# A change to a kernel

A Trainium2 kernel in raw Bass. Each change is traced through the code before it is run; then its result is given, and at the end why.

## The inputs

The reference program's inputs, by name, type and shape:

~~~text
x: float32 [6250, 128]
src: int32 [100000]
dst: int32 [100000]
edge_attr_32: float32 [100000, 32]
edge_weight: float32 [100000]
L0_gnn_W1: float32 [128, 128]
L0_gnn_b1: float32 [128]
L0_gnn_W2: float32 [128, 1]
L0_gnn_b2: float32 [1]
L0_gnn_W4: float32 [128, 128]
L0_gnn_b4: float32 [128]
L1_gnn_W0: float32 [128, 128]
L1_gnn_b0: float32 [128]
L1_gnn_W1: float32 [128, 128]
L1_gnn_b1: float32 [128]
L1_gnn_attention: float32 [2, 4, 32]
L1_gnn_scale: float32 [2, 4, 32]
L1_gnn_offset: float32 [2, 4, 32]
L2_gnn_Wq: float32 [128, 128]
L2_gnn_bq: float32 [128]
L2_gnn_Wk: float32 [128, 128]
L2_gnn_bk: float32 [128]
L2_gnn_Wv: float32 [128, 128]
L2_gnn_bv: float32 [128]
L2_gnn_We: float32 [32, 8]
L2_gnn_be: float32 [8]
L2_gnn_Wo: float32 [128, 128]
L2_gnn_bo: float32 [128]
L2_gnn_ln1_g: float32 [128]
L2_gnn_ln1_b: float32 [128]
L2_gnn_W1: float32 [128, 512]
L2_gnn_b1: float32 [512]
L2_gnn_W2: float32 [512, 128]
L2_gnn_b2: float32 [128]
L2_gnn_ln2_g: float32 [128]
L2_gnn_ln2_b: float32 [128]
L3_gnn_W1: float32 [128, 128]
L3_gnn_a_src1: float32 [4, 32]
L3_gnn_a_dst1: float32 [4, 32]
L3_gnn_b1: float32 [128]
L3_gnn_W2: float32 [128, 128]
L3_gnn_a_src2: float32 [4, 32]
L3_gnn_a_dst2: float32 [4, 32]
L3_gnn_b2: float32 [128]
~~~

## The kernel

This version passes the check below. Parts that the changes do not touch are left out, as marked.

~~~python
import concourse.bass as bass
from concourse import mybir
from contextlib import ExitStack
F32 = mybir.dt.float32
I32 = mybir.dt.int32
BF16 = mybir.dt.bfloat16
ALU = mybir.AluOpType
ACT = mybir.ActivationFunctionType
AX = mybir.AxisListType
N = 6250
E = 100000
D = 128
P = 128
CH = 784
EP = P * CH
B = 14
NG = CH // B
IT = NG // 2
NB = 49
NP = NB * P
KB = 7
KG = NB // KB
# ... lines 23 to 29 left out
ROW = 132
ITEM = 138
TURN = {0: 0, 2: 1, 3: 2, 4: 3}
# ... lines 33 to 35 left out
GW = [256, 136, 264, 136, 136]
VO = [128, 0, 128, 0, 0]
SW = [129, 136, 144, 136, 136]
ZW = [ROW, ROW, ROW, 4, 4]
GMAX, SMAX = max(GW), max(SW)
BIAS = ["L0_gnn_b1", "L0_gnn_W2", "L0_gnn_b4", "L1_gnn_b0", "L1_gnn_b1", "att", "scale0", "scale1",
# ... lines 42 to 45 left out
    def __init__(self, sem, start=0):
        self.sem, self.count = sem, start
    def add(self, by=1):
# ... lines 49 to 51 left out
def build(nc, a, out):
    with ExitStack() as ctx:
        def sb(name, shape, dt=F32):
            return ctx.enter_context(nc.sbuf_tensor(name, shape, dt))
        def sem(name):
            return ctx.enter_context(nc.semaphore(name))
        def dram(name, shape, dt=F32):
            return nc.dram_tensor(name, shape, dt, kind="Internal").ap()
        table = {p: dram(f"table{p}", [NP, GW[p]]) for p in TURN}
# ... lines 61 to 71 left out
        rows = sb("rows", [P, 2 * B * GMAX])
# ... lines 73 to 76 left out
        X = sb("X", [P, NB, D])
        aux = sb("aux", [P, NB, 136])
        src = sb("src", [P, CH + 2 * B], I32)
        cont = sb("cont", [P, CH])
        digits = sb("digits", [P, CH])
# ... lines 82 to 85 left out
        bias = sb("bias", [P, len(BIAS), D])
        ident = sb("ident", [P, P])
# ... lines 88 to 90 left out
        bias3f = sb("bias3f", [P, 2 * D], BF16)
        lncol = sb("lncol", [P, 2])
        chains = [sb(f"chain{k}", [P, P]) for k in range(2)]
# ... lines 94 to 97 left out
        W1 = sb("W1", [P, 4 * D])
        W2 = sb("W2", [P, 4, D])
# ... lines 100 to 115 left out
        small = sb("small", [P, 12, 56])
# ... lines 117 to 127 left out
        xT = rows[:, o:o + KB * P]
# ... lines 129 to 133 left out
        x1s = [t2, rows[:, o:o + KB * P].rearrange("p (b d) -> p b d", d=P)]
# ... lines 135 to 142 left out
        halves = small[:, 7, 0:KB * 6].rearrange("p (b k) -> p b k", k=6)
        spreadv = small[:, 8, 0:KB * 2].rearrange("p (b k) -> p b k", k=2)
# ... lines 145 to 172 left out
        scr = ebuf[:, o + 506:o + 506 + NB]
        endf = ebuf[:, o + 556:o + 556 + NB]
        highi = dflat[:, 0:CH].bitcast(I32)
        highf = dflat[:, CH:2 * CH]
        lowf = dflat[:, 2 * CH:3 * CH]
# ... lines 178 to 183 stand in the diff
        dhotH = [hot_turned(rows, ntile + s * (B * NB // 2), NB) for s in range(2)]
        o = ntile + B * NB
        dlowb = rows[:, o:o + CH // 2].bitcast(BF16)
        dhighb = rows[:, o + CH // 2:o + CH].bitcast(BF16)
        o += CH
        dcnt = rows[:, o:o + NB]
        dincl = rows[:, o + 64:o + 64 + NB]
        begf = rows[:, o + 128:o + 128 + NB]
        dends = rows[:, o + 192:o + 192 + NB]
        dhas = rows[:, o + 256:o + 256 + NB]
        dscr = rows[:, o + 320:o + 320 + NB]
        tA, tB = dflat[:, 0:P], dflat[:, P:2 * P]
# ... lines 196 to 204 stand in the diff
        same = [hot(rows, ntile + s * ntile // 2, P) for s in range(2)]
        hotH = [hot_turned(rows, 2 * ntile + s * (B * NB // 2), NB) for s in range(2)]
        o = 2 * ntile + B * NB
        picked = rows[:, o:o + B * NB].rearrange("p (b w) -> p b w", w=NB)
# ... lines 209 to 215 left out
        srows = [rows[:, k * (B + 1) * ITEM:(k + 1) * (B + 1) * ITEM].rearrange("p (b k) -> p b k", k=ITEM) for k in range(3)]
        attrT = rows[:, 3 * (B + 1) * ITEM:3 * (B + 1) * ITEM + 512]
        exqs = [rows[:, 6760 + k * 64:6760 + k * 64 + 4 * (B + 1)] for k in range(2)]
# ... lines 219 to 228 left out
        chain_gate = rows[:, 5120:5120 + (B + 1) * 132]
# ... lines 230 to 244 left out
        mm256 = psMf[:, 0:KB * 256].rearrange("p (b d) -> p b d", d=256)
        mmX = psX[:, 0:KB * D].rearrange("p (b d) -> p b d", d=D)
# ... lines 247 to 324 left out
        dve_step = sem("dve_step")
# ... lines 326 to 354 left out
        n_norm = sem("n_norm")
        n_evict = sem("n_evict")
        n_open = sem("n_open")
        bias3_ready = sem("bias3_ready")
# ... lines 359 to 365 stand in the diff
        head_ready = sem("head_ready")
        proj_read = sem("proj_read")
        x1_ready = sem("x1_ready")
        y_ready = sem("y_ready")
        n_x = sem("n_x")
        n_t = sem("n_t")
        n_kept = sem("n_kept")
        n_xT = sem("n_xT")
        n_mm = sem("n_mm")
        n_stage = sem("n_stage")
# ... lines 376 to 379 left out
        tab_saved = sem("tab_saved")
# ... lines 381 to 385 left out
        def bb(name):
            return BIAS.index(name)
        def grp(it):
            return bass.ds(it * KB, KB)
# ... lines 390 to 406 left out
        def _(sp):
# ... lines 408 to 484 left out
            for ph in range(6):
                if ph < 5:
                    for g in range(KG if ph else 0):
                        sp.wait_ge(n_stage, KG * ph + g + 1)
                        if ph != 1:
                            sp.dma_start(table[ph].rearrange("(b p) w -> p b w", p=P)[:, grp(g), :],
                                         stage[:, 0:KB * GW[ph]].rearrange("p (b w) -> p b w", b=KB)).then_inc(tab_saved, 16)
                        sp.dma_start(dst_table[ph].rearrange("(b p) w -> p b w", p=P)[:, grp(g), :],
                                     zslot(ph, g)[:, 0:KB * ZW[ph]].rearrange("p (b w) -> p b w", b=KB)).then_inc(dtab_saved, 16)
                else:
                    for g in range(KG - 1):
                        sp.wait_ge(n_stage, KG * ph + g + 1)
                        sp.dma_start(out[0:(NB - 1) * P, :].rearrange("(b p) w -> p b w", p=P)[:, grp(g), :],
                                     X[:, grp(g), :]).then_inc(outp, 16)
                    sp.wait_ge(n_stage, KG * 6)
                    sp.dma_start(out[(NB - KB) * P:(NB - 1) * P, :].rearrange("(b p) w -> p b w", p=P),
                                 X[:, NB - KB:NB - 1, :]).then_inc(outp, 16)
                    sp.dma_start(out[(NB - 1) * P:N, :], X[0:ROWS, NB - 1, :]).then_inc(outp, 16)
# ... lines 503 to 511 left out
                    sp.wait_ge(sort_open, 1)
                    low_digits(0)
                view = spread[ph].rearrange("(p c) d -> p c d", c=CH)
                for g in range(KG - ZS, KG):
                    sp.wait_ge(scattered[g % ZS], scattered_at(ph, g))
# ... lines 517 to 522 stand in the diff
                        sp.wait_ge(dst_used, g + 1 + ph * NG)
                        sp.dma_start(dstf[:, g % 2, :, :].rearrange("p b d -> p (b d)"),
                                     view[:, g * B:(g + 1) * B, :].rearrange("p b d -> p (b d)")).then_inc(dst_landed[g % 2], 16)
                        if ph == 1 and g < NG - 1:
                            low_digits(g + 1)
# ... lines 528 to 545 left out
        def _(pool):
# ... lines 547 to 552 left out
            pool.memset(X[:, NB - 1, :], 0.0).then_inc(zero_tile, 1)
            pool.iota(nodei, pattern=[[P, NB]], base=0, channel_multiplier=1).then_inc(pool_const, 1)
            pool.memset(ident[:, :], 0.0).then_inc(pool_const, 1)
# ... lines 556 to 583 left out
            def spread_rows(ph, g):
                pool.wait_ge(n_stage, KG * ph + g + 1)
# ... lines 586 to 590 left out
            for ph in range(6):
# ... lines 592 to 629 left out
                else:
# ... lines 631 to 633 left out
                    else:
                        pool.wait_ge(tab_saved, 16 * KG * TURN[ph])
                    for it in range(IT):
                        for s in range(2):
                            g = it * 2 + s
                            pool.wait_ge(idx_staged, g + (1 + TURN[ph] * (NG + 2)))
                            pool.wait_ge(rows_used, g + (1 + TURN[ph] * NG))
# ... lines 641 to 646 left out
                    for s in range(2):
                        pool.wait_ge(sums_saved[s], 16 + 16 * IT * (TURN[ph] + 1))
# ... lines 649 to 657 left out
        def _(pe):
# ... lines 659 to 672 left out
            pe.matmul(dcells, ident[:, :], zrow[:, 0:NB], start=False, stop=True, skip_group_check=True).then_inc(dhist_done, 1)
# ... lines 674 to 677 left out
            pe.transpose(psX[0:NB, 128:128 + P], dends, ident[:, :]).then_inc(endsT_ready, 1)
# ... lines 679 to 705 left out
            def source_bases():
# ... lines 707 to 710 left out
                pe.transpose(psT[0:NB, 0:P], endf, ident[:, :]).then_inc(ends1_T, 1)
# ... lines 712 to 734 left out
            for ph in range(5):
# ... lines 736 to 740 left out
                def project(k):
                    if k >= 3:
                        pe.wait_ge(n_stage, KG * ph + k - 2)
                    for b in range(KB):
                        pe.matmul(mmO[:, b, :], onesb[:, :], bias3f[:, 0:D], start=b % 4 == 0, stop=False, skip_group_check=True)
                    turn_x(t1, head_ready, k + 1)
                    for b in range(KB):
                        m = pe.matmul(mmO[:, b, :], xT[:, b * P:(b + 1) * P], Wo[:, :], start=False, stop=True, skip_group_check=True)
                    m.then_inc(n_mm, 1)
                def table_rows(k):
# ... lines 751 to 753 left out
                    if k:
                        pe.wait_ge(n_stage, KG * ph + k)
                    for b in range(KB):
                        pe.matmul(mmH[:, b, :], xT[:, b * P:(b + 1) * P], WA[3][:, 0:D], start=True, stop=True)
                        m = pe.matmul(mmA[:, b, :], xT[:, b * P:(b + 1) * P], WA[3][:, D:D + 8], start=True, stop=True)
                    m.then_inc(n_mm, 1)
                if ph == 3:
                    pe.wait_ge(bias3f_ready, 1)
                    project(0)
                    for k in range(KG):
                        turn_x(x1s[k % 2], x1_ready, k + 1)
                        for i in range(8):
                            if i >= 2:
                                gel.add()
# ... lines 768 to 779 stand in the diff
                            for c in range(4):
                                m = pe.matmul(mmX[:, b, :], hT[:, c, b * P:(b + 1) * P], W2[:, c, :], start=False, stop=(c == 3), skip_group_check=True)
                        m.then_inc(n_ff2, 1)
                        if k:
                            table_rows(k - 1)
                    table_rows(KG - 1)
                for g in range(KG if ph != 3 else 0):
                    free = KG * ph + g
                    if ph == 1:
                        if g:
                            pe.wait_ge(n_evict, g)
                        else:
                            pe.wait_ge(bias3_ready, 1)
                            pe.wait_ge(n_stage, KG)
                        for b in range(KB):
                            pe.matmul(mm256[:, b, :], onesb[:, :], bias3[:, :], start=b % 2 == 0, stop=False, skip_group_check=True)
# ... lines 796 to 798 left out
                    entry = fresh[g % 2] if ph == 2 else t1
                    turn(KB, lambda b: entry[:, b, 0:D] if ph else X[:, g * KB + b, :]).then_inc(n_t, 1)
                    xt.add()
                    pe.wait_ge(n_xT, xt.value())
# ... lines 803 to 810 stand in the diff
                        if ph == 2:
                            m = pe.matmul(mmX[:, b, :], xT[:, b * P:(b + 1) * P], Wv[:, :], start=True, stop=True)
                    m.then_inc(n_mm, 1)
                    if ph == 0 and g:
# ... lines 815 to 819 left out
                if ph == 1:
# ... lines 821 to 825 left out
                    for it in range(IT):
                        for s in range(2):
# ... lines 828 to 830 left out
                            for q in range(4):
                                w = P if q < 3 else 64
                                m = pe.transpose(psT[0:w, q * P:(q + 1) * P], attr[:, s, q * P:q * P + w], ident[:, :])
# ... lines 834 to 844 left out
                if ph == 0:
                    pe.matmul(psX[:, 0:F], chains[0][:, :], last[:, 0:F], start=True, stop=True).then_inc(st_carry, 1)
# ... lines 847 to 862 left out
        def _(act):
# ... lines 864 to 876 left out
            def save_first_tables(g):
                act.wait_ge(n_stage, g + 1)
# ... lines 879 to 883 left out
            act.activation(endT, psX[0:NB, 128:128 + P], ACT.Copy).then_inc(ends_copied, 1)
            def low_digits():
                act.wait_ge(lowT_done, 1)
                act.activation(lowT[:, 0:4, :].rearrange("r b c -> r (b c)"), psT[0:LB, 0:512], ACT.Copy)
                act.activation(lowT[:, 4:7, :].rearrange("r b c -> r (b c)"), psT[0:LB, 512:7 * P], ACT.Copy).then_inc(lowT_copied, 1)
            def source_ends():
                act.wait_ge(ends1_T, 1)
                act.wait_ge(ends_saved, 16)
                act.activation(endT, psT[0:NB, 0:P], ACT.Copy).then_inc(ends1_copied, 1)
            def payloads():
# ... lines 894 to 896 left out
                for g in range(NG):
# ... lines 898 to 903 left out
                    act.activation(payload[:, s, :, ROW:ROW + 4], heldS[:, :, D:ROW], ACT.Copy).then_inc(held_copied, 1)
                    act.activation(payload[:, s, :, ITEM - 2], ew[:, ce], ACT.Copy)
                    act.activation(payload[:, s, :, ITEM - 1], src[:, ce], ACT.Copy).then_inc(payload_ready, 1)
            def sorted_pass():
# ... lines 908 to 920 left out
                for g in range(NG):
# ... lines 922 to 924 left out
                    act.activation(attrT[0:64, 3 * P:4 * P], psT[0:64, 3 * P:4 * P], ACT.Copy).then_inc(attr_copied, 1)
# ... lines 926 to 934 left out
            for ph in range(6):
                def turned(how=ACT.Copy):
# ... lines 937 to 939 left out
                    act.activation(xT[:, 512:KB * P], psT[:, 512:KB * P], how).then_inc(n_xT, 1)
                def exponentials(g):
                    act.wait_ge(exp_asked, KG * (ph - 4) + g + 1)
                    act.activation(small[:, 4 - 2 * (g % 2), 0:56], small[:, 3 - 3 * (g % 2), 0:56], ACT.Exp).then_inc(exp_done, 1)
# ... lines 944 to 952 left out
                def centre(k, tile, done):
                    act.wait_ge(n_norm, k + 1)
                    for b in range(KB):
                        m = act.activation(tile[:, b, :], tile[:, b, :], ACT.Identity, scale=small[:, 10, b:b + 1], bias=small[:, 9, b:b + 1])
                    m.then_inc(done, 1)
                def inner(k):
                    root(1, KB, 0)
                    centre(2 * KG + max(2 * k - 1, 0), x1s[k % 2], x1_ready)
# ... lines 961 to 963 left out
                def evict(g):
                    act.wait_ge(n_mm, KG + g + 1)
                    z3 = zslot(1, g)[:, 0:KB * ROW].rearrange("p (b w) -> p b w", b=KB)
# ... lines 967 to 971 left out
                    act.activation(z3[:, :, 0:D], mm256[:, :, D:2 * D], ACT.Relu)
                    act.activation(msg[:, 0:KB * D].rearrange("p (b d) -> p b d", d=D), mm256[:, :, 0:D], ACT.Relu).then_inc(n_evict, 1)
                def normed(g):
                    act.wait_ge(n_norm, KG * 4 + g + 1)
                    for b in range(KB):
                        m = act.activation(X[:, g * KB + b, :], mixed[g % 2][:, b, :], ACT.Identity, scale=small[:, 10, b:b + 1], bias=small[:, 9, b:b + 1])
                    m.then_inc(n_stage, 1)
                def features(g):
# ... lines 980 to 983 left out
                        root(1, 28, 1)
                        root(1, KB, 0)
                        centre(KG + g, fresh[g % 2], n_x)
                    if ph == 4:
# ... lines 988 to 995 stand in the diff
                        if g < KG - 1:
                            exponentials(g + 1)
                        root(1, KB, 0)
                    if ph in (0, 1, 2):
                        turned()
                    if ph in (1, 2):
                        act.activation(X[:, grp(g), :], fresh[g % 2] if ph == 2 else t1[:, :, 0:D], ACT.Copy).then_inc(n_kept, 1)
                def keep(g):
                    turned()
                    act.activation(X[:, grp(g), :], yqs[g % 2], ACT.Copy).then_inc(n_kept, 1)
                if ph == 3:
                    turned()
                    inner(0)
                    for k in range(KG):
                        turned()
                        for i in range(8):
                            ff.add()
                            act.wait_ge(n_ff, ff.value())
                            act.activation(hT[:, i // 2, i % 2 * 448:(i % 2 + 1) * 448], psM[:, 2 + i % 2, 0:448], ACT.Gelu,
                                           scale=1.0, bias=b1c[:, i // 2:i // 2 + 1]).then_inc(n_gelu, 1)
# ... lines 1016 to 1046 left out
                else:
                    act.wait_ge(rows_used, 2 + TURN[ph] * NG)
                    for s in range(2):
                        act.activation(idx[:, s, :], src[:, s * B:(s + 1) * B], ACT.Copy).then_inc(idx_staged, 1)
                def chain_gates(g):
                    act.activation(chain_gate.rearrange("p (f b) -> p f b", b=B + 1)[:, :, 1:B + 1],
                                   cont[:, g * B:(g + 1) * B].unsqueeze(1).to_broadcast([P, F, B]), ACT.Copy).then_inc(gates_ready, 1)
                if ph >= 3:
                    act.wait_ge(n_stage, KG * (ph + 1))
                    act.wait_ge(n_kept, 3 * KG)
                    chain_gates(0)
                for it in range(IT if ph != 1 else 0):
                    for s in range(2):
                        g = it * 2 + s
                        act.wait_ge(scores_ready, g + (1 + ph * NG))
                        if ph == 0:
                            act.activation(ex[:, s * B:(s + 1) * B], ex[:, s * B:(s + 1) * B], ACT.Exp, scale=-1.0, bias=b2b[:, 0:1]).then_inc(gate_ready, 1)
# ... lines 1064 to 1070 left out
                        else:
                            n = H * (B + 1)
                            act.activation((chain_exq if ph >= 3 else exq)[:, 0:n], df[:, 0:n], ACT.Exp).then_inc(weights_ready, 1)
                            act.wait_ge(sums_saved[s], it * 16 + (16 + 16 * IT * TURN[ph]))
# ... lines 1075 to 1082 left out
                        act.wait_ge(rows_used, g + (3 + TURN[ph] * NG))
                        act.activation(idx[:, s, :], src[:, bass.ds((g + 2) * B, B)], ACT.Copy).then_inc(idx_staged, 1)
                        act.wait_ge(sums_ready, g + (1 + ph * NG))
                        if ph >= 3:
                            act.activation(S3[:, :, 0:F], chain_msg.rearrange("p (f b) -> p b f", b=B + 1)[:, 1:B + 1, :], ACT.Copy).then_inc(states_turned, 1)
# ... lines 1088 to 1090 left out
                        if ph:
                            act.wait_ge(next_ready, g + 1 + TURN[ph] * NG - NG)
# ... lines 1093 to 1106 left out
        def _(dve):
            st = Steps(dve_step)
            def link(ins):
                ins.then_inc(dve_step, 1)
                st.add()
                dve.wait_ge(dve_step, st.value())
# ... lines 1113 to 1115 left out
            def tell(ins, steps):
                ins.then_inc(steps.sem, 1)
                steps.add()
                dve.wait_ge(steps.sem, steps.value())
            def tt(o_, a_, b_, op):
                return dve.tensor_tensor(o_, a_, b_, op)
            def ts(o_, a_, s1, op0, s2=None, op1=None):
                if op1 is None:
                    return dve.tensor_scalar(o_, a_, s1, None, op0)
                return dve.tensor_scalar(o_, a_, s1, s2, op0, op1)
            def cp(o_, a_):
                return dve.tensor_scalar(o_, a_, 1.0, None, ALU.mult)
            def stt(o_, a_, s_, b_, op0, op1):
                return dve.scalar_tensor_tensor(o_, a_, s_, b_, op0, op1)
            def red(o_, a_, op=ALU.add):
                return dve.tensor_reduce(o_, a_, AX.X, op)
# ... lines 1132 to 1151 left out
            for g in range(NG):
# ... lines 1153 to 1155 left out
                tt(dhotH[s], dhighb[:, ce].unsqueeze(1).to_broadcast([P, NB, B]), numbers[:, 0:NB, :], ALU.is_equal).then_inc(dhist_ready, 1)
# ... lines 1157 to 1182 left out
            def first_edges():
                link(ts(tA, ident[:, :], dstF[:, 0:1], ALU.mult))
                dve.tensor_scalar(tB, ident[:, :], dstF[:, CH - 1:CH], None, ALU.mult).then_inc(diag_ready, 1)
# ... lines 1186 to 1191 left out
            def chain_masks(k, first, last):
                link(stt(chains[k][:, :], psX[:, 0:P], last, tmpm, ALU.is_equal, ALU.mult))
                link(stt(fars[k][:, :], psX[:, P:2 * P], first, tmp2, ALU.is_equal, ALU.mult))
                link(ts(fars[k][:, :], fars[k][:, :], -1.0, ALU.add, BIG, ALU.mult))
            def fold_weights():
                for p, (ks, kd) in ((3, ("L3_gnn_a_src1", "L3_gnn_a_dst1")), (4, ("L3_gnn_a_src2", "L3_gnn_a_dst2"))):
                    for k, name in enumerate((ks, kd)):
                        link(tt(fixr[:, 0:D], WA[p][:, 0:D], bias[:, bb(name), :], ALU.mult))
                        link(red(WA[p][:, D + 4 * k:D + 4 * k + 4], fixr[:, 0:D].rearrange("p (h d) -> p h d", h=4)))
            def mark_sources(g):
                ce = slice(g * B, (g + 1) * B)
                tt(hotS, lowb[:, ce].unsqueeze(1).to_broadcast([P, P, B]), numbers, ALU.is_equal)
                tt(hotSH, highb[:, ce].unsqueeze(1).to_broadcast([P, NB, B]), numbers[:, 0:NB, :], ALU.is_equal).then_inc(hist_ready, 1)
            def split_two(first, parts, rest, tile):
                two = bias[:, bb(first):bb(first) + 2, :].rearrange("p k d -> p (k d)")
                link(dve.tensor_copy(parts[0], two))
                link(tt(rest, two, parts[0], ALU.subtract))
                link(dve.tensor_copy(parts[1], rest))
                link(tt(rest, rest, parts[1], ALU.subtract))
                link(dve.tensor_copy(parts[2], rest))
                link(ts(tile, parts[0], ident[:, 0:1], ALU.mult))
                link(stt(tile, parts[1], ident[:, 1:2], tile, ALU.mult, ALU.add))
                return stt(tile, parts[2], ident[:, 2:3], tile, ALU.mult, ALU.add)
            def split_biases():
# ... lines 1216 to 1226 stand in the diff
                    link(ts(one, one, 0.5, ALU.mult))
                both = bias[:, bb("offset1"), :]
                link(tt(both, both, bias[:, bb("offset0"), :], ALU.add))
                link(ts(both, both, 0.5, ALU.mult))
            def source_bases():
# ... lines 1232 to 1236 left out
                link(tt(incl, incl, psX[:, 320:320 + NB], ALU.subtract))
# ... lines 1238 to 1240 left out
                link(ts(has, cnt, 0.0, ALU.is_gt))
                link(stt(scr, endf, float(-1 - EP), has, ALU.add, ALU.mult))
                link(ts(nidx[:, 2, 0:NB], scr, float(EP), ALU.add))
                link(dve.memset(mark, 1.0))
                link(dve.memset(mark.rearrange("p (w b) -> p w b", b=16)[:, :, 0:1], 0.0))
            def hold_row(holds, g, j):
# ... lines 1247 to 1251 left out
                if g == 0 and j == 0:
                    m = cp(heldS[:, 0, :], zrow[:, :])
                else:
                    m = stt(heldS[:, j, :], heldS[:, (j - 1) % B, :], cont[:, g * B + j:g * B + j + 1], dstf[:, g % 2, j, :], ALU.mult, ALU.add)
# ... lines 1256 to 1260 left out
            def build(g):
# ... lines 1262 to 1270 left out
                tt(same[s], same[s], earlier.unsqueeze(1).to_broadcast([P, B, P]), ALU.mult).then_inc(built, 1)
                dve.wait_ge(built, g + 3)
            def place_edges(holds, g):
# ... lines 1274 to 1291 left out
                note(red(spot[:, :], picked))
# ... lines 1293 to 1297 left out
                cp(place[:, s, :], spot[:, :]).then_inc(place_ready, 1)
# ... lines 1299 to 1302 left out
            def sort_edges():
# ... lines 1304 to 1306 left out
                link(cp(earlier, tmpm))
# ... lines 1308 to 1311 left out
                link(ts(cell[:, :, B], base, 1.0, ALU.mult))
# ... lines 1313 to 1316 left out
                    hold_row(holds, 0, j)
                dve.wait_ge(dst_used, 2 + NG + 1)
                for g in range(NG):
                    place_edges(holds, g)
# ... lines 1321 to 1327 stand in the diff
                    s, ce = g % 2, slice(g * B, (g + 1) * B)
                    if g >= 2:
                        dve.wait_ge(hist_used, g - 1)
                    tt(early_hotS[s], lowb[:, ce].unsqueeze(1).to_broadcast([P, P, B]), numbers, ALU.is_equal)
                    tt(early_hotSH[s], highb[:, ce].unsqueeze(1).to_broadcast([P, NB, B]), numbers[:, 0:NB, :], ALU.is_equal).then_inc(hist_ready, 1)
# ... lines 1333 to 1338 left out
            fr = Steps(ff2_read)
            heads_told = Steps(head_ready)
            pr = Steps(proj_read)
            stg = Steps(n_stage)
# ... lines 1343 to 1345 left out
            f2 = t2[:, :, 0:D]
            tn = Steps(n_t)
            kp = Steps(n_kept)
            def bcol(name):
                return bias[:, bb(name), :].unsqueeze(1).to_broadcast([P, KB, D])
            def h4(ap, h):
                return ap.rearrange("p b (h d) -> p b h d", h=h)
            def sm(k, h):
                return small[:, k, 0:KB * h].rearrange("p (b h) -> p b h", h=h)
# ... lines 1355 to 1359 left out
            def ask_spread(t):
                for b in range(KB):
                    m = dve.bn_stats(halves[:, b, :], t[:, b, :])
# ... lines 1363 to 1373 left out
            def take_spread():
# ... lines 1375 to 1377 left out
                stt(small[:, 9, 0:KB], spreadv[:, :, 0], -1.0, small[:, 10, 0:KB], ALU.mult, ALU.mult).then_inc(n_norm, 1)
# ... lines 1379 to 1392 left out
            def sorted_pass():
# ... lines 1394 to 1426 left out
                def below_max(g):
                    fronted()
                    tt(df[:, 0:n], sc[:, 0:n], mx[:, 0:n], ALU.subtract).then_inc(scores_ready, 1)
# ... lines 1430 to 1434 left out
                def weigh(g):
                    e3x = hb(exqs[g % 2])[:, :, 1:B + 1]
                    dve.wait_ge(weights_ready, NG + g + 1)
                    tt(e3x, e3x, srows[g % 3][:, 1:B + 1, ITEM - 2].unsqueeze(1).to_broadcast([P, H, B]), ALU.mult).then_inc(weighed, 1)
                def messages(g):
# ... lines 1440 to 1444 left out
                    tt(msgp[:, 0:AR * F].rearrange("p (b h d) -> p b h d", b=AR, h=H), h4(srows[g % 3][:, 1:AR + 1, 0:F], H),
                       eq[:, :, 1:AR + 1].rearrange("p h b -> p b h").unsqueeze(3).to_broadcast([P, AR, H, d1]), ALU.mult).then_inc(sorted_used, 1)
# ... lines 1447 to 1463 left out
                def edge_bias(g):
                    dve.wait_ge(ebias_done, g + 2)
                    tt(e3[:, :, g * B:(g + 1) * B], psX[:, 0:8 * B].rearrange("p (b h) -> p h b", h=8),
                       beb[:, :].unsqueeze(2).to_broadcast([P, 8, B]), ALU.add).then_inc(ebias_kept, 1)
# ... lines 1468 to 1472 left out
                dve.tensor_scalar(tB, ident[:, :], cslast[1], None, ALU.mult).then_inc(diag1_ready, 1)
# ... lines 1474 to 1525 left out
            for ph in range(6):
                if ph < 5:
                    st4 = stage[:, 0:KB * GW[ph]].rearrange("p (b w) -> p b w", b=KB)
# ... lines 1529 to 1531 left out
                    elif ph == 2:
                        link(dve.memset(h4(st4[:, :, D:GW[2]], 8)[:, :, :, 16:17], 1.0))
                    elif ph > 2:
                        link(dve.memset(h4(st4[:, :, 0:132], 4)[:, :, :, 32:33], 1.0))
                if ph > 0:
                    H, d1, F = HEADS[ph - 1], HD1[ph - 1], FW[ph - 1]
                def head(g):
                    dve.wait_ge(nrow_in[g % NS], nrow_at(3, g))
                    R = nrows[g % NS][:, 0:KB * SW[2]].rearrange("p (b w) -> p b w", b=KB)
                    Rh = h4(R[:, :, 0:F], 8)
                    link(ts(sm(2, 8), Rh[:, :, :, 16], 1e-8, ALU.add))
                    link(dve.reciprocal(sm(2, 8), sm(2, 8)))
                    tell(tt(h4(f1, 8), Rh[:, :, :, 0:16], sm(2, 8).unsqueeze(3).to_broadcast([P, KB, 8, 16]), ALU.mult), heads_told)
                    tell(dve.memset(small[:, 11, 0:1], 0.0), usd)
                def inner(g):
                    x1 = x1s[g % 2]
                    mm.add()
                    dve.wait_ge(n_mm, mm.value())
                    tell(tt(x1, mmO, X[:, grp(g), :], ALU.add), pr)
# ... lines 1551 to 1569 stand in the diff
                    for _ in range(3):
# ... lines 1571 to 1591 stand in the diff
                    tt(asked[:, 28:56].rearrange("p (b h) -> p b h", h=4), own, sm(5, 4), ALU.subtract).then_inc(exp_asked, 1)
                def features(g, first=False):
                    Xg = X[:, grp(g), :]
                    Ag = aux[:, grp(g), 0:D]
                    if ph == 2 and not first:
                        if g >= 2:
                            dve.wait_ge(n_t, tn.value() - 1)
                            dve.wait_ge(n_kept, kp.value() - 1)
                    elif not first and ph < 5:
                        dve.wait_ge(n_t, tn.value())
                    if ph == 1 and not first or ph in (2, 4) and first:
                        dve.wait_ge(n_kept, kp.value())
# ... lines 1604 to 1608 left out
                    if ph == 1:
                        link(tt(f1, Xg, R[:, :, D:D + 1].to_broadcast([P, KB, D]), ALU.mult))
                        tell(tt(f1, f1, R[:, :, 0:D], ALU.subtract), usd)
                        link(tt(f1, f1, Ag, ALU.add))
                        centre(f1)
                    if ph == 2:
                        Rh = h4(R[:, :, 0:F], 4)
                        fa = fresh[g % 2]
                        link(ts(sm(2, 4), Rh[:, :, :, 32], 1e-10, ALU.max))
                        link(dve.reciprocal(sm(2, 4), sm(2, 4)))
                        tell(tt(h4(fa, 4), Rh[:, :, :, 0:32], sm(2, 4).unsqueeze(3).to_broadcast([P, KB, 4, 32]), ALU.mult), usd)
                        norm(fa, f2, 4, fa)
                        link(tt(fa, fa, bcol("scale0"), ALU.mult))
                        link(tt(fa, fa, Ag, ALU.add))
                        link(tt(fa, fa, Xg, ALU.add))
                        centre(fa)
                    if ph in (4, 5):
                        Rh = h4(R[:, :, 0:F], 4)
                        both = small[:, 4 - 2 * (g % 2), 0:56]
                        e1 = both[:, 0:28].rearrange("p (b h) -> p b h", h=4)
                        e2 = both[:, 28:56].rearrange("p (b h) -> p b h", h=4)
                        mix = f1 if ph == 4 else mixed[g % 2]
                        dve.wait_ge(exp_done, KG * (ph - 4) + g + 1)
                        link(tt(sm(6, 4), Rh[:, :, :, 32], e1, ALU.mult))
                        link(tt(sm(6, 4), sm(6, 4), e2, ALU.add))
                        link(dve.reciprocal(sm(6, 4), sm(6, 4)))
                        pair = both.rearrange("p (k c) -> p k c", k=2)
                        link(tt(pair, pair, small[:, 6, 0:28].unsqueeze(1).to_broadcast([P, 2, 28]), ALU.mult))
                        if ph == 5 and g >= 2:
                            dve.wait_ge(n_stage, KG * 5 + g - 1)
# ... lines 1639 to 1645 stand in the diff
                        else:
                            link(tt(mix, mix, bcol("L3_gnn_b2"), ALU.add))
                        if g < KG - 1:
                            ask_exponentials(g + 1)
                        if ph == 5:
                            link(stt(mix, mix, 0.0, Xg, ALU.max, ALU.add))
                            ask_spread(mix)
                def tables(g):
                    Ag = aux[:, grp(g), 0:D]
                    mm.add()
                    dve.wait_ge(n_evict, g + 1) if ph == 1 else dve.wait_ge(n_mm, mm.value())
                    if ph == 0:
                        st4 = first_stage[g % 2][:, 0:KB * GW[0]].rearrange("p (b w) -> p b w", b=KB)
                        if g >= 2:
                            dve.wait_ge(tab_first[g % 2], 16 * (g // 2))
                    else:
                        st4 = stage[:, 0:KB * GW[ph]].rearrange("p (b w) -> p b w", b=KB)
                        if g and ph != 1:
                            dve.wait_ge(tab_saved, 16 * (KG * (TURN[ph] - 1) + g))
                    z3 = zslot(ph, g)[:, 0:KB * ZW[ph]].rearrange("p (b w) -> p b w", b=KB)
# ... lines 1666 to 1672 left out
                    m1 = mmH if ph == 3 else mm256[:, :, 0:D]
                    scores = mmA if ph == 3 else mm256[:, :, D:D + 8]
                    m2 = mm256[:, :, D:2 * D]
                    if ph == 0:
                        link(cp(st4[:, :, 0:D], m1))
                        link(cp(st4[:, :, D:2 * D], X[:, grp(g), :]))
                        link(tt(Ag, m2, bcol("L0_gnn_b4"), ALU.add))
                        spread_free()
                        tell(tt(z3[:, :, 0:D], m1, bcol("L0_gnn_b1"), ALU.add), stg)
                        link(tt(Ag, Ag, indeg[:, grp(g)].unsqueeze(2).to_broadcast([P, KB, D]), ALU.mult))
                        link(tt(Ag, Ag, X[:, grp(g), :], ALU.add))
                    if ph == 1:
                        link(tt(f2, z3[:, :, 0:D], bcol("att"), ALU.mult))
                        link(red(sm(2, 4), h4(f2, 4)))
                        tell(stt(z3[:, :, D:ROW], sm(2, 4), 0.2, sm(2, 4), ALU.mult, ALU.max), stg)
                        norm(f3, f2, 4, f3)
                        link(tt(f3, f3, bcol("scale1"), ALU.mult))
                        tell(tt(Ag, f3, bcol("offset1"), ALU.add), opn)
                    if ph == 2:
                        link(tt(st4[:, :, 0:D], m1, bcol("L2_gnn_bq"), ALU.add))
                        link(tt(h4(st4[:, :, D:GW[2]], 8)[:, :, :, 0:16], h4(mmX, 8), h4(bcol("L2_gnn_bv"), 8), ALU.add))
                        spread_free()
# ... lines 1695 to 1707 stand in the diff
                    head(1)
                    for k in range(KG):
                        if k:
                            outer_first(k - 1)
                        if k >= 2:
# ... lines 1713 to 1717 left out
                        if k < KG - 2:
                            head(k + 2)
                    outer_first(KG - 1)
                    tables(KG - 2)
                    outer_second(KG - 1)
# ... lines 1723 to 1731 stand in the diff
                        features(g + 1)
                        if ph < 5:
                            tables(g)
                        if ph == 0:
# ... lines 1736 to 1744 left out
                if ph == 0:
# ... lines 1746 to 1751 left out
                    link(ts(b2b[:, :], b2b[:, :], -1.0, ALU.mult))
# ... lines 1753 to 1773 left out
                if ph != 1:
                    for s in range(2):
                        dve.wait_ge(sums_saved[s], 16 + 16 * IT * TURN[ph])
                    link(dve.memset(sums[:, (2 * B - 1) * W:2 * B * W], 0.0))
                    if ph >= 3:
                        dve.wait_ge(n_kept, kp.value())
# ... lines 1780 to 1821 left out
                def turn(it, last):
                    for s in range(2):
# ... lines 1824 to 1829 left out
                        dve.wait_ge(rows_landed[s], it * (16 * B) + (16 * B + TURN[ph] * IT * 16 * B))
# ... lines 1831 to 1842 left out
                        else:
# ... lines 1844 to 1851 left out
                            if g:
                                dve.wait_ge(next_ready, g + (TURN[ph] - 1) * NG)
# ... lines 1854 to 1859 left out
                            dve.wait_ge(sums_saved[s], it * 16 + (16 + 16 * IT * TURN[ph]))
                            dve.wait_ge(weights_ready, g + (1 + NG * ph))
                            e3x = hb(exq)[:, :, 1:B + 1]
                            note(tt(fixr[:, 0:F].rearrange("p (h d) -> p h d", h=H), Sp[:, 0:F].rearrange("p (h d) -> p h d", h=H),
                                    hb(exq)[:, :, 0].unsqueeze(2).to_broadcast([P, H, d1]), ALU.mult))
                            tell(tt(msgp[:, 0:B * F].rearrange("p (b h d) -> p b h d", b=B, h=H), h4(G3[:, :, V:V + F], H),
                                    e3x.rearrange("p h b -> p b h").unsqueeze(3).to_broadcast([P, B, H, d1]), ALU.mult), ru)
# ... lines 1867 to 1870 left out
                        for j in range(B):
# ... lines 1872 to 1882 left out
                            m = stt(S3[:, j, 0:A], prev, same_chain(g)[:, j:j + 1], part[:, j * A:(j + 1) * A], ALU.mult, ALU.add)
# ... lines 1884 to 1889 left out
                            if wide and ahead:
                                if ph == 0 and j == 0:
                                    dve.wait_ge(hist_used, g + 1)
                                hold(g + 1, j)
# ... lines 1894 to 1899 stand in the diff
                        link(cp(hb(sc)[:, :, 0], hb(mx)[:, :, B]))
                        link(ts(hb(nf)[:, :, 1:B + 1], same_chain(0).unsqueeze(1).to_broadcast([P, H, B]), -1.0, ALU.add, BIG, ALU.mult))
                    if wide:
                        dve.wait_ge(dst_landed[0], 16 + 16 * IT * ph)
# ... lines 1904 to 1924 left out
                if ph > 1:
                    dve.wait_ge(next_ready, TURN[ph] * NG)
# ... lines 1927 to 1929 left out
                dve.tensor_tensor(dg, ident[:, :].unsqueeze(1).to_broadcast(three), last[:, F:F + H].unsqueeze(2).to_broadcast(three),
                                  ALU.mult).then_inc(st_diag, 1)
                dve.wait_ge(st_max, ph)
                link(tt(vv, psMf[:, 0:H * P].rearrange("p (h c) -> p h c", h=H), fars[int(ph == 1)][:, :].unsqueeze(1).to_broadcast(three), ALU.add))
                link(red(fixk[:, 0:H], vv, ALU.max))
                dve.tensor_tensor(vv, vv, fixk[:, 0:H].unsqueeze(2).to_broadcast(three), ALU.subtract).then_inc(st_diff, 1)
# ... lines 1936 to 1938 left out
                dve.tensor_tensor(fixm[:, 1, 0:H], fixk[:, 0:H], fixk[:, 8:8 + H], ALU.subtract).then_inc(fix_pair, 1)
# ... lines 1940 to 1979 left out
~~~

## The check

Each version is built for the chip and then run in the instruction-level simulator with its race detector on. The run must end, and the outputs must be finite and agree with the reference within bounds. A version can fail by a data race, a semaphore race, a deadlock, NaN or inf, wrong values, a read of memory that it has not written, or a refusal by the build. The simulator fills memory that was never written with NaN and refuses most reads of bytes that still belong to an earlier tile. The race detector takes semaphore waits and drains, with what follows from them, as order. Queue order serves between TensorE's matmuls and transposes, except in the row-tile case below; on another engine it does not order a compute instruction's write after an earlier compute instruction's read, whatever the distance. It also counts as data races, when nothing orders them, two engines on one PSUM bank and 32-partition quadrant, reads included; two matmuls from different row tiles of one tiling mode into one bank and quadrant; and two Pool instructions in which different Q7 cores both read or both write the same 16 partitions, the cores being counted from each operand's start partition. A wait on an engine's compute instruction covers its earlier compute instructions. Most reads of SBUF or PSUM bytes last written under another tensor's name are refused, padding included.

## Change 1, to the kernel above

~~~diff
--- before.py
+++ after.py
@@ -178,6 +178,8 @@
         keyf = dflat[:, 3 * CH:4 * CH]
         lowb = digits[:, 0:CH // 2].bitcast(BF16)
         highb = digits[:, CH // 2:CH].bitcast(BF16)
+        own_score = digits[:, 0:NB * 4].rearrange("p (b h) -> p b h", h=4)
+        gain1 = chains[1]
         lowT = msg[0:LB, 0:7 * P // 2].bitcast(BF16).rearrange("r (b c) -> r b c", b=7)
         zeros = sums[:, 0:B * ROW]
         dhotL = [hot_turned(rows, s * ntile // 2, P) for s in range(2)]
@@ -196,9 +198,10 @@
         o = 2 * CH
         parts3 = [ebuf[:, o + k * D:o + (k + 1) * D].bitcast(BF16) for k in range(3)]
         rest3 = ebuf[:, o + 3 * D:o + 5 * D]
-        o = 2 * B * GMAX - 5 * D
-        parts3f = [rows[:, o + k * D:o + (k + 1) * D].bitcast(BF16) for k in range(3)]
-        rest3f = rows[:, o + 3 * D:o + 5 * D]
+        auxflat = aux[:, :, :].rearrange("p b d -> p (b d)")
+        o = NB * 136 - 5 * D
+        parts3f = [auxflat[:, o + k * D:o + (k + 1) * D].bitcast(BF16) for k in range(3)]
+        rest3f = auxflat[:, o + 3 * D:o + 5 * D]
         outer = dflat[:, 512:512 + 2 * ITEM].rearrange("p (e k) -> p e k", k=ITEM)
         cslast = [outer[:, e, ITEM - 1:ITEM] for e in range(2)]
         hotL = [hot_turned(rows, s * ntile // 2, P) for s in range(2)]
@@ -359,7 +362,7 @@
         n_actd = sem("n_actd")
         exp_asked = sem("exp_asked")
         exp_done = sem("exp_done")
-        own_kept = sem("own_kept")
+        own_in = sem("own_in")
         next_ready = sem("next_ready")
         shift_done = sem("shift_done")
         bias3f_ready = sem("bias3f_ready")
@@ -517,6 +520,8 @@
                 if ph == 0:
                     sp.wait_ge(diag_done, 1)
                 if ZW[ph] == 4:
+                    sp.wait_ge(tab_saved, 16 * KG * TURN[ph])
+                    sp.dma_start(aux[:, :, :], table[ph].rearrange("(b p) w -> p b w", p=P)).then_inc(own_in, 16)
                     sp.dma_start(dflat[:, 0:CH * 4], view.rearrange("p c d -> p (c d)")).then_inc(slim_in, 16)
                 if ZW[ph] == ROW:
                     for g in range(NG):
@@ -768,12 +773,14 @@
                                 pe.wait_ge(n_gelu, gel.value())
                             pe.matmul(psM[:, 2 + i % 2, 0:448], W1[:, i // 2 * P:(i // 2 + 1) * P],
                                       xT[:, i % 2 * 448:(i % 2 + 1) * 448], start=True, stop=True).then_inc(n_ff, 1)
-                        if k < KG - 1:
-                            project(k + 1)
                         if k:
                             pe.wait_ge(ff2_read, k)
                         for b in range(KB):
                             pe.matmul(mmX[:, b, :], onesb[:, :], bias3f[:, D:2 * D], start=b % 4 == 0, stop=False, skip_group_check=True)
+                        for b in range(KB):
+                            pe.matmul(mmX[:, b, :], xT[:, b * P:(b + 1) * P], gain1[:, :], start=False, stop=False, skip_group_check=True)
+                        if k < KG - 1:
+                            project(k + 1)
                         gel.add(2)
                         pe.wait_ge(n_gelu, gel.value())
                         for b in range(KB):
@@ -803,8 +810,6 @@
                     w = 256 if ph < 3 else 136
                     if free and ph != 1:
                         pe.wait_ge(n_stage, free)
-                    if ph == 4 and g:
-                        pe.wait_ge(own_kept, g)
                     for b in range(KB):
                         m = pe.matmul(mm256[:, b, 0:w], xT[:, b * P:(b + 1) * P], WA[ph][:, :], start=ph != 1, stop=True,
                                       skip_group_check=ph == 1)
@@ -988,8 +993,6 @@
                         turned(ACT.Relu)
                         if g < KG - 1:
                             exponentials(g + 1)
-                        act.wait_ge(n_stage, KG * ph + g + 1)
-                        act.activation(aux[:, grp(g), 0:D], mm256[:, :, 0:D], ACT.Copy).then_inc(own_kept, 1)
                     if ph == 5:
                         if g:
                             normed(g - 1)
@@ -1216,11 +1219,32 @@
                 link(dve.tensor_copy(onesb[:, :], ones[:, :]))
                 split_two("L1_gnn_b0", parts3, rest3, bias3[:, :]).then_inc(bias3_ready, 1)
                 dve.wait_ge(bias3_ready, 1)
-            def fold_first_norm():
-                link(ts(W1[:, :], W1[:, :], lncol[:, 0:1], ALU.mult))
-                link(tt(bias[:, bb("L2_gnn_b2"), :], bias[:, bb("L2_gnn_b2"), :], bias[:, bb("L2_gnn_ln1_b"), :], ALU.add))
-                split_two("L2_gnn_bo", parts3f, rest3f, bias3f[:, :]).then_inc(bias3f_ready, 1)
-                dve.wait_ge(bias3f_ready, 1)
+            def fold_norms(g):
+                one = small[:, 0, 0:4]
+                b2, bo = bias[:, bb("L2_gnn_b2"), :], bias[:, bb("L2_gnn_bo"), :]
+                if g == 4:
+                    link(ts(W1[:, :], W1[:, :], lncol[:, 0:1], ALU.mult))
+                if g == 6:
+                    link(red(one, W2[:, :, :]))
+                    link(ts(one, one, 1.0 / D, ALU.mult))
+                    link(tt(W2[:, :, :], W2[:, :, :], one.unsqueeze(2).to_broadcast([P, 4, D]), ALU.subtract))
+                if g == 8:
+                    link(tt(b2, b2, bias[:, bb("L2_gnn_ln1_b"), :], ALU.add))
+                    link(red(one[:, 0:1], b2))
+                    link(ts(one[:, 0:1], one[:, 0:1], 1.0 / D, ALU.mult))
+                    link(ts(b2, b2, one[:, 0:1], ALU.subtract))
+                    link(tt(bo, bo, bias[:, bb("L2_gnn_ln2_b"), :], ALU.subtract))
+                if g == 10:
+                    link(ts(one[:, 0:1], lncol[:, 0:1], 1.0 / D, ALU.mult))
+                    link(ts(gain1[:, :], ident[:, :], lncol[:, 0:1], ALU.mult, one[:, 0:1], ALU.subtract))
+                if g == 12:
+                    split_two("L2_gnn_bo", parts3f, rest3f, bias3f[:, :]).then_inc(bias3f_ready, 1)
+                    dve.wait_ge(bias3f_ready, 1)
+                if g == 14:
+                    dve.wait_ge(n_kept, 2 * KG)
+                if g >= 14 and g % 4 == 2 and g // 4 - 3 < KG:
+                    Xg = X[:, grp(g // 4 - 3), :]
+                    link(tt(Xg, Xg, bcol("L2_gnn_ln2_b"), ALU.add))
             def halve_scales():
                 for k in range(2):
                     one = bias[:, bb(f"scale{k}"), :]
@@ -1321,7 +1345,6 @@
                     dve.wait_ge(dst_used, 2 + NG + min(g + 2, NG))
                     if g == 2:
                         fold_weights()
-                        fold_first_norm()
             source_digits()
             def mark_early(k):
                 for g in (2 * k, 2 * k + 1):
@@ -1551,19 +1574,16 @@
                     spread_of(x1)
                 def outer_first(g):
                     y = yqs[g % 2]
-                    dve.wait_ge(x1_ready, g + 1)
                     dve.wait_ge(n_kept, kp.value() - min(g, 1))
-                    link(tt(y, x1s[g % 2], bcol("L2_gnn_ln1_g"), ALU.mult))
                     ff2.add()
                     dve.wait_ge(n_ff2, ff2.value())
-                    tell(tt(y, y, mmX, ALU.add), fr)
                     for b in range(KB):
-                        m = dve.bn_stats(halves[:, b, :], y[:, b, :])
+                        m = dve.bn_stats(halves[:, b, :], mmX[:, b, :])
                     link(m)
                     for b in range(KB):
                         m = dve.bn_aggr(spreadv[:, b, :], halves[:, b, :])
                     link(m)
-                    v, r, q, m0 = (small[:, 8, 14 + KB * k:14 + KB * (k + 1)] for k in range(4))
+                    v, r, q = (small[:, 8, 14 + KB * k:14 + KB * (k + 1)] for k in range(3))
                     link(ts(v, spreadv[:, :, 1], 1e-5, ALU.add))
                     link(ts(r.bitcast(I32), v.bitcast(I32), 1, ALU.arith_shift_right))
                     link(ts(r.bitcast(I32), r.bitcast(I32), -1.0, ALU.mult, float(0x5f3759df), ALU.add))
@@ -1571,21 +1591,18 @@
                         link(tt(q, r, r, ALU.mult))
                         link(stt(q, q, -0.5, v, ALU.mult, ALU.mult))
                         link(stt(r, q, 1.5, r, ALU.add, ALU.mult))
-                    link(stt(m0, spreadv[:, :, 0], -1.0, r, ALU.mult, ALU.mult))
                     for b in range(KB):
-                        m = ts(y[:, b, :], y[:, b, :], r[:, b:b + 1], ALU.mult, m0[:, b:b + 1], ALU.add)
-                    link(m)
+                        m = stt(y[:, b, :], mmX[:, b, :], r[:, b:b + 1], bias[:, bb("L2_gnn_ln2_g"), :], ALU.mult, ALU.mult)
+                    tell(m, fr)
                 def outer_second(g):
                     y = yqs[g % 2]
-                    link(tt(y, y, bcol("L2_gnn_ln2_g"), ALU.mult))
-                    link(tt(y, y, bcol("L2_gnn_ln2_b"), ALU.add))
                     link(tt(y, y, X[:, grp(g), :], ALU.add))
                     spread_of(y)
                     kp.add()
                 def ask_exponentials(g):
                     dve.wait_ge(nrow_in[g % NS], nrow_at(ph, g))
                     mR = nrows[g % NS][:, 0:KB * SW[ph - 1]].rearrange("p (b w) -> p b w", b=KB)[:, :, F:F + 4]
-                    own = aux[:, grp(g), D:D + 4]
+                    own = own_score[:, grp(g), :]
                     asked = small[:, 3 - 3 * (g % 2), 0:56]
                     link(tt(sm(5, 4), mR, own, ALU.max))
                     tt(asked[:, 0:28].rearrange("p (b h) -> p b h", h=4), mR, sm(5, 4), ALU.subtract)
@@ -1639,7 +1656,8 @@
                         tell(tt(h4(mix, 4), Rh[:, :, :, 0:32], e1.unsqueeze(3).to_broadcast([P, KB, 4, 32]), ALU.mult), usd)
                         if ph == 5 and g:
                             take_spread()
-                        link(tt(h4(f2, 4), h4(Ag, 4), e2.unsqueeze(3).to_broadcast([P, KB, 4, 32]), ALU.mult))
+                        own = h4(aux[:, grp(g), 0:132], 4)[:, :, :, 0:32]
+                        link(tt(h4(f2, 4), own, e2.unsqueeze(3).to_broadcast([P, KB, 4, 32]), ALU.mult))
                         link(tt(mix, mix, f2, ALU.add))
                         if ph == 4:
                             tell(tt(mix, mix, bcol("L3_gnn_b1"), ALU.add), x)
@@ -1695,13 +1713,11 @@
                         tell(tt(z3[:, :, 0:D], m2, bcol("L2_gnn_bk"), ALU.add), stg)
                     if ph in (3, 4):
                         link(cp(h4(st4[:, :, 0:132], 4)[:, :, :, 0:32], h4(m1, 4)))
-                        if ph == 3:
-                            link(cp(Ag, m1))
                         link(cp(st4[:, :, 132:136], scores[:, :, 0:4]))
                         spread_free()
                         link(cp(z3, scores[:, :, 4:8]))
                         link(tt(sm(2, 4), st4[:, :, 132:136], z3, ALU.add))
-                        tell(stt(aux[:, grp(g), D:D + 4], sm(2, 4), 0.2, sm(2, 4), ALU.mult, ALU.max), stg)
+                        tell(stt(own_score[:, grp(g), :], sm(2, 4), 0.2, sm(2, 4), ALU.mult, ALU.max), stg)
                 if ph == 3:
                     head(0)
                     inner(0)
@@ -1723,9 +1739,8 @@
                     tables(KG - 1)
                     tn.add(XS[3] * KG)
                 else:
-                    if ph == 5:
-                        dve.wait_ge(own_kept, KG)
                     if ph in (4, 5):
+                        dve.wait_ge(own_in, 16 * (ph - 3))
                         ask_exponentials(0)
                     features(0, first=True)
                     for g in range(KG - 1):
@@ -1894,6 +1909,8 @@
                         dve.wait_ge(sums_ready, su.value())
                         if wide and ahead:
                             dve.wait_ge(dst_used, du.value())
+                        if ph == 2:
+                            fold_norms(g)
                 wr = Steps(weights_ready)
                 if ph != 1:
                     if ph:
~~~

### Trace

**Step 1. The hunks in order.**
- New views: `own_score` = `digits` 0:196, and `gain1 = chains[1]`.
- `parts3f`/`rest3f` move from the end of `rows` to the end of `aux`, columns 6024:6664.
- Semaphore `own_kept` becomes `own_in`.
- SP: for phases 3 and 4, a `tab_saved` wait and a DMA of `table[ph]` into `aux`, ahead of `slim_in`.
- PE, phase 3: extra matmuls `xT` x `gain1` into `mmX`; `project(k+1)` moves behind them. In phase 4 the `own_kept` wait goes.
- ACT, phase 4: the `n_stage` wait and the copy into `aux` go.
- DVE: `fold_first_norm` becomes `fold_norms(g)`, run in phase 2's edge pass instead of `sort_edges`.
- DVE: `outer_first`/`outer_second` read `mmX` directly and drop x1, the mean and ln2_b.
- DVE: scores go to `own_score`, values come from `aux`, and the waits become `own_in`.

**Step 2. Is the algebra the same?** `gain1[p,j]` = ident·g_p − g_p/128. So `xT.T @ gain1` is g·x1 less its row mean. `W2` [P,4,128] loses each row's mean through `red(one, W2)` into four columns. `b2 + ln1_b` loses its own mean. The sum in `mmX` is therefore the old y minus its mean, and `mmX * r * ln2_g` is the old normalised y times the gain. `bo` loses ln2_b while X gains it, so `mmO + X` is unchanged, and `y + X` supplies the missing ln2_b. `split_two` at g=12 reads both bias rows after g=8 changed them. W1 still gets its lncol factor once. The values agree.

**Step 3. Are all X groups shifted, once?** The condition is g>=14, g%4==2, g//4−3<7. g=14 gives 0, g=18 gives 1, g=26 gives 3, g=38 gives 6; g=42 gives 7 and is refused. The call stands in the `for s` body of `turn`, in phase 2, and NG=56. ACT last writes X in phase 2 with `n_kept`. Phases 1 and 2 give 7 each, and `dve.wait_ge(n_kept, 2 * KG)` waits for 14. PE's phase 2 transposes read `fresh`, not X. Closed.

**Step 4. Who else holds the scratch of `fold_norms`?** Phase 2's `features` reads `Ag` on DVE with links before the edge pass, and phase 2's tables write no `aux`, so the tail is free. Each part is written by `tensor_copy` before use. `one` is `small[:,0,0:4]`; the printed users of that row are the normalisations and the exponentials of phases 4 and 5, none in phase 2's edge pass. The parts of `small` defined in left-out lines cannot be checked. `chains[1]`: DVE picks `fars[int(ph == 1)]`, and PE's printed carry in phase 0 uses `chains[0]`. Index 1 belongs to phase 1's pass, over before phase 2's edges. PE reads `gain1` only after `pe.wait_ge(bias3f_ready, 1)`, raised at g=12, after g=4, 6 and 10; links complete those writes.

**Step 5. Is W2's load ordered before DVE's first touch?** The load and its waits are left out. The write comes late, in phase 2, rather than in the sort where W1 and lncol were already touched. Nothing printed shows a missing wait.

**Step 6. xT and the moved `project`.** For trip k, xT holds transposed x1 of k after the first `turn_x`. The ff matmuls read it, then bias, then `gain1`; only then does `project(k+1)` transpose `t1`, after which ACT overwrites xT. ACT's copy follows PE's transposes, so the reads are done. `n_mm` still arrives as project(k+1), then table_rows(k−1). `mmX` flags: bias starts at b=0 and b=4, the first 128-column slices of its two banks; `gain1` and W2 accumulate with start=False. By the PSUM page of the Trainium skill, the start clears the bank's bits, so each slice is first overwritten, then added to.

**Step 7. Can the move deadlock?** At k=0 no `ff2_read` wait stands before project(1). At k=1 PE waits for 1, told by `outer_first(0)`, which needs `n_ff2` from PE's trip 0 and an earlier `n_kept`. At k=3 it needs `outer_first(2)`, whose `n_ff2` came in trip 2. `outer_first(k-1)` opens DVE's trip k. inner(k+1) needs project(k+1); its call is in left-out lines. inner(1) needs no `ff2_read`, and a later inner(k+1) placed in trip k stands behind `outer_first(k-1)`. At k=6 there is no project. No cycle appears.

**Step 8. Races around `outer_first`.** The `x1_ready` wait went, but `n_ff2` is raised by PE after it waited for `x1_ready`. The write of `x1s` for k+1 waits for project(k+1), later on PE than the transpose of x1 for k−1. `mmX` is now read by stats and scale until `tell(m, fr)`; PE's next write there waits for `ff2_read` k. The window opens at `n_ff2` as before. `stt` takes one PSUM tensor, an SBUF [P,1] scalar and an SBUF row, which is legal. y is written after both waits, later than before.

**Step 9. The `aux` DMA.** `tab_saved` rises by 16·7 in phases 2, 3 and 4, so 224 for phase 3 (TURN 2) and 336 for phase 4 (TURN 3) mean the full table has landed. As the DMA page demands, the wait comes before the dependent DMA. Shapes: [128,49,136] on both sides. Columns 0:132 are four groups of 33 with values in 0:32, which `own` picks. In phase 4 the write follows the last table, and on DVE `features(6)` with its linked `aux` read precedes `tables(6)`. DVE waits for 16 in phase 4 and 32 in phase 5. The second DMA cannot issue before DVE has passed the first wait.

**Step 10. `own_score` and the removed waits.** Phase 3 writes all seven groups before phase 4 reads them, under the name `digits`. Printed users of `lowb`/`highb` belong to histograms and sorting, before phase 3. In phase 4 `tables(g)` rewrites group g after `features(g)` waited for `exp_done`, so both reads are over. The ACT reader of `mm256` is gone, and PE's `n_stage` wait covers DVE's reads. ACT's exponentials for g+1 wait for `exp_asked`, issued after DVE finished with the slot of g−1.

**Step 11. Weighing.** No fault follows from the printed lines. The riskiest new access is the DMA into `aux`, closed by `sp.wait_ge(tab_saved, 16 * KG * TURN[ph])` with the DVE's `own_in` waits. What remains is the unseen load of W2 and unseen users of `small`, `digits` and `chains[1]`. The forecast is a pass.

Verdict before the run: it passes the check (chance of passing: 82 in 100).

### Result

The version failed with a data race.

~~~text
RaceCondition: Single-core race (core 0)
WRITE(small) without proper synchronization with prior op WRITE(small) which is Activation instruction #3315, but this WRITE is only synchronized with Activation instructions through #3312.
Prior Instruction I-26904 : ACT Activation wait:S[exp_asked]>=4 out=[dt.float32@small_set+112:[[672, 128], [1, 56]]] in=[dt.float32@small_set:[[672, 128], [1, 56]], 0, 1, 0] func=ActivationFunctionType.Exp  update:S[exp_done]++1
Current Instruction I-45958 : DVE TensorTensor wait:S[dve_step]>=1654 out=[dt.float32@small_set+112:[[672, 128], [1, 28]]] in=[dt.float32@rows_set+132:[[7392, 128], [136, 7], [1, 4]], dt.float32@dstf_set+3612:[[3696, 128], [1, 28]]] op=AluOpType.add  update:S[dve_step]++1
~~~

## Trying a fix

The prior write is ACT's `exponentials(3)` in phase 4: `exp_asked` at 4, output `small` row 2, since 2*56 = 112. The current write is DVE's `link(tt(sm(2, 4), st4[:, :, 132:136], z3, ALU.add))`, in `tables(1)`. `features(2)` asks for group 3; `tables(1)` follows and overwrites row 2, which `features(3)` still has to read. Formerly ACT, after `exponentials(2)`, waited for `n_stage` 4*KG+2, raised at the end of `tables(1)`, before it could reach `exponentials(3)`. The change removed that wait together with the copy. Group 5 against `tables(3)` has the same fault. The repair tried here puts ACT's write after the scratch use. Restoring only the wait does so for every group; another scratch row would rest on left-out users of `small`.

~~~diff
--- before.py
+++ after.py
@@ -994,4 +994,5 @@
                         if g < KG - 1:
                             exponentials(g + 1)
+                        act.wait_ge(n_stage, KG * ph + g + 1)
                     if ph == 5:
                         if g:
~~~

ACT reaches `exponentials(g + 2)` only after `tables(g)` has told `n_stage`, so row 2 is free of scratch when the exponentials land, and `features(g + 2)` reads them before the next scratch use. The wait needs only the transposes and `exp_done` that ACT gave before it, as in the passing kernel, so no cycle arises. The copy stays out. The remaining risk is a fault hidden later, in phase 5's use of `aux` or in the final values. Chance of passing: 88 in 100.

The patched version passed the check.

The run confirms that the restored `n_stage` wait orders the two writes, and no second fault shows; it settles nothing about the chip. The copy stays out. The patch cures the fault with more order than needed: only the waits of trips 1 and 3 protect row 2, ahead of `exponentials(3)` and `exponentials(5)`. "The wait needs only the transposes and `exp_done`" is false: `tables` also waits for `n_mm` and `tab_saved`.

## Why change 1 failed

A signal that asks for a result orders nothing that the asking engine does afterwards. `exp_asked` at 4 covers DVE's work up to `ask_exponentials(3)`, and `tables(1)` comes later. Before change 1 ACT's `n_stage` wait for 30 protected the row; PE transposes group 2 before its own `n_stage` wait, so PE does not restore that order.

A chip could be harmed: by the Trainium skill's architecture page, engines run in parallel and meet only through semaphores. Either write may land last, spoiling group 3's exponentials or group 1's own scores.

The trace in hindsight. Step 10 went wrong. It closed the removed ACT block with "The ACT reader of `mm256` is gone, and PE's `n_stage` wait covers DVE's reads". That treats the deleted `act.wait_ge(n_stage, KG * ph + g + 1)` as guarding only the deleted copy, and never asks what else stood behind it on ACT.

The step's last sentence, that exponentials follow `exp_asked` "issued after DVE finished with the slot of g−1", holds only for the slot as storage of exponentials. DVE reuses row 2 as scratch afterwards.

The printed code showed it: `sm(k, h)` maps to `small[:, k, 0:KB * h]`, `tables` uses `sm(2, 4)`, and the output row 4 − 2·(3 % 2) is 2. Step 4 looked at `small` only for row 0. Step 11 named unseen users of `small` as a remaining risk, while the clash lay between printed ones.

To carry over. When a change removes a wait together with the access beside it, list every later instruction on that engine that the wait also held back. Compare their buffers, shared scratch rows included and with indices such as `4 - 2 * (g % 2)` evaluated, against what the signalling engine still writes before its increment.
